# A change to a kernel

A Trainium2 kernel in raw Bass. Each change is traced through the code before it is run; then its result is given, and at the end why.

## The inputs

From the reference program:

~~~python
kernel_name = 'mk_seq_preln_d1_jaxref_r4_368b89'
~~~

The reference program's inputs, by name, type and shape:

~~~text
L0_attn_hidden_states: float32 [16, 1024, 256]
L0_attn_in_proj_w: float32 [1024, 256]
L0_attn_conv_w: float32 [512, 4]
L0_attn_conv_b: float32 [512]
L0_attn_x_proj_w: float32 [96, 512]
L0_attn_dt_proj_w: float32 [512, 64]
L0_attn_dt_proj_b: float32 [512]
L0_attn_A_log: float32 [512, 16]
L0_attn_D: float32 [512]
L0_attn_out_proj_w: float32 [256, 512]
L0_ffn_ln1_weight: float32 [256]
L0_ffn_ln1_bias: float32 [256]
L0_ffn_ln2_weight: float32 [256]
L0_ffn_ln2_bias: float32 [256]
L0_ffn_qkv_weight: float32 [512, 256]
L0_ffn_proj_weight: float32 [256, 256]
L0_ffn_router_weight: float32 [256, 8]
L0_ffn_moe_w1: float32 [8, 256, 1024]
L0_ffn_moe_w2: float32 [8, 1024, 256]
~~~

## The kernel

This version passes the check below. Parts that the changes do not touch are left out, as marked.

~~~python
from contextlib import ExitStack
import concourse.bass as bass
from concourse import mybir
F32 = mybir.dt.float32
BF16 = mybir.dt.bfloat16
I32 = mybir.dt.int32
ALU = mybir.AluOpType
ACT = mybir.ActivationFunctionType
AXX = mybir.AxisListType.X
P = 128
S, L, H = 16, 1024, 256
TOKENS = S * L
DI, NS, R, TAPS = 512, 16, 64, 4
CH = DI // P
KH = H // P
T = 512
TB = T // P
HALVES = L // T
EPS = 1e-5
# ... lines 20 to 26 stand in the diff
    def sb(self, name, shape, dtype=F32):
        return self.ctx.enter_context(self.nc.sbuf_tensor(self.prefix + name, shape, dtype))
    def ps(self, name, shape, dtype=F32):
        return self.ctx.enter_context(self.nc.psum_tensor(self.prefix + name, shape, dtype))
    def sem(self, name):
        return self.ctx.enter_context(self.nc.semaphore(self.prefix + name))
def count(block, per_block, done):
    b, half = block
    return b * (HALVES * per_block) + (half * per_block + done)
def wait(eng, sem, value):
    if isinstance(value, int) and value <= 0:
        return
    eng.wait_ge(sem, value)
def wait_apart(eng, sem, value, passed):
    if isinstance(value, int) and value <= 0:
# ... lines 42 to 48 stand in the diff
    POSITIONS = UNITS * PC
    RING = 4
    POOL_UNITS = [u for u in range(UNITS) if u % 5 in (1, 3)]
# ... lines 52 to 61 stand in the diff
            REST, REST, ("dt", 0, 1), ("out", 0, 4), ("dt", 1, 1), ("out", 1, 4), ("dt", 2, 1), REST, ("dt", 3, 1),
            REST, REST, ("z", 0, KH), ("z", 1, KH), ("z", 2, KH), ("z", 3, KH), REST, REST, REST, REST]
# ... lines 64 to 72 left out
    for kind, i, n in SIDE:
# ... lines 74 to 96 left out
    with ExitStack() as ctx:
        al = Allocator(nc, ctx, "m_")
        sb, sem = al.sb, al.sem
# ... lines 100 to 108 left out
        ident = sb("ident", [P, P])
# ... lines 110 to 135 left out
        h = sb("h", [P, RING, PC, T])
# ... lines 137 to 150 stand in the diff
        act_passed = sem("act_passed")
        x_loaded = sem("x_loaded")
# ... lines 153 to 179 left out
        summed = sem("summed")
# ... lines 181 to 188 stand in the diff
        def after(q):
            return (q[0], q[1] + 1) if q[1] < HALVES - 1 else (q[0] + 1, 0)
# ... lines 191 to 206 left out
        def _(sp):
            def wait_then(sem_, value):
                wait_apart(sp, sem_, value, sp_passed)
            def load_x(q):
                if not first(q):
                    wait_then(ln_done, count(q, 1, 0))
                sp.dma_start(xin[:], x_blocks[q[0], q[1]]).then_inc(x_loaded, 16)
# ... lines 214 to 219 left out
            def store_rows(q):
                wait_then(prep_taken, count(q, PREPS, prep_done("dbl", 0)))
                sp.dma_start(rows_bc[q[1], 0], dbl[96:96 + NS, q[1]]).then_inc(rows_stored, 16)
                sp.dma_start(rows_bc[q[1], 1], dbl[R:R + NS, q[1]]).then_inc(rows_stored, 16)
            def load_b(q, u):
# ... lines 225 to 227 left out
                sp.dma_start(bb[:, u % RING], rows_bc[q[1], 0, u % NS].partition_broadcast(P)).then_inc(b_loaded[u % RING], 16)
            def load_c(q, k):
# ... lines 230 to 234 left out
                sp.dma_start(cb[:, k % 2], rows_bc[q[1], 1, POOL_UNITS[k] % NS].partition_broadcast(P)).then_inc(c_loaded[k % 2], 16)
            load_x((0, 0))
            for dst, src in ((w_in[:], w["in_T"].rearrange("(k p) e -> p k e", p=P)),
# ... lines 238 to 242 left out
                sp.dma_start(dst, src).then_inc(s_weights, 16)
            sp.wait_ge(s_const, 7)
            w_xT = w["x_T"].rearrange("(c p) e -> p c e", p=P)
# ... lines 246 to 252 stand in the diff
            def body(b, last):
                for half in range(HALVES):
                    q = (b, half)
                    ends = last and half == HALVES - 1
                    for u in range(UNITS):
                        if u + RING - 1 < UNITS or not ends:
                            load_b(*unit_at(q, u + RING - 1))
                        to, later = unit_at(q, u + 2)
                        if later in POOL_UNITS and not (ends and to is not q):
                            load_c(to, POOL_UNITS.index(later))
                        if first(q) and u + 1 in POOL_UNITS and u == 0:
                            load_c(q, 0)
                        if u == 0 and not last:
# ... lines 266 to 273 stand in the diff
                            store_result(before(q))
            sequences(sp, body)
            g = (S - 1, HALVES - 1)
# ... lines 277 to 287 stand in the diff
            nc.gpsimd.memset(ident[:], 0.0).then_inc(s_const, 1)
# ... lines 289 to 292 left out
            nc.gpsimd.affine_select(out=ident[:], in_=ident[:], compare_op=ALU.not_equal, fill=1.0,
                                    base=0, pattern=[[-1, P]], channel_multiplier=1).then_inc(s_const, 1)
            for part, row in enumerate((0, 32, 64)):
                pool.wait_ge(s_const, 8 + part)
                nc.gpsimd.affine_select(out=pick[:], in_=pick[:], compare_op=ALU.not_equal, fill=1.0,
                                        base=-row, pattern=[[-1, NS], [0, P]], channel_multiplier=1).then_inc(s_const, 1)
            def inverse_deviation(q):
                wait(pool, stats_done, count(q, 2, 2))
                wait(pool, ln_done, count(q, 1, 0))
                nc.gpsimd.tensor_tensor(rstd[:], moments[:, :, 1], eps[:], ALU.add).then_inc(rstd_done, 1)
                nc.gpsimd.tensor_tensor(shift[:], moments[:, :, 0], minus_one[:], ALU.mult).then_inc(rstd_done, 1)
# ... lines 304 to 306 left out
                nc.gpsimd.tensor_tensor(shift[:], shift[:], rstd[:], ALU.mult).then_inc(rstd_done, 1)
            def du_part(q, part):
                cs = slice(part * PC, (part + 1) * PC)
                wait(pool, delta_done, count(q, CH, (part + 1) * PC))
                nc.gpsimd.tensor_tensor(du[:, q[1], cs], delta[:, q[1], cs], xc[:, q[1], cs], ALU.mult).then_inc(du_done, 1)
# ... lines 312 to 335 left out
            def body(b, last):
                for half in range(HALVES):
                    q = (b, half)
                    ends = last and half == HALVES - 1
                    for u in range(UNITS):
                        if u in DU_AT and not ends:
                            du_part(after(q), DU_AT.index(u))
                        if u + 2 < UNITS or not ends:
                            make_dbu(*unit_at(q, u + 2))
                        to, earlier = unit_at(q, u - 1)
                        if earlier in POOL_UNITS and not (first(q) and u == 0):
                            weigh_state(to, earlier)
                        if u == STATS_AT // PC + 2 and not last:
                            inverse_deviation(after(after(q)))
# ... lines 350 to 456 left out
            def body(b, last):
                for half in range(HALVES):
                    scan_block((b, half), last and half == HALVES - 1, not last)
# ... lines 460 to 564 left out
            def body(b, last):
                for half in range(HALVES):
                    scan_block((b, half), last and half == HALVES - 1, not last)
# ... lines 568 to 576 left out
        def _(pe):
# ... lines 578 to 653 left out
            def sum_unit(q, u):
# ... lines 655 to 666 left out
                ins.then_inc(summed, 1)
# ... lines 668 to 684 left out
            def body(b, last):
                for half in range(HALVES):
                    scan_block((b, half), last and half == HALVES - 1)
# ... lines 688 to 691 left out
            for k, (kind, i) in enumerate(out_uses):
# ... lines 693 to 699 stand in the diff
    PAIR = HEADS // KV
    GROUPS = PLACES // GL
    SP2 = S // GROUPS
    ITEMS = BLOCKS * GROUPS
    COLS = GL * PAIR * S
    SEGS = COLS // S
    X_RING, RES_RING, SIDE_BANKS = 4, 3, 4
# ... lines 707 to 711 left out
    RESIDUAL, PROJ, STATS2, NORM2, ROUTER = 21, 22, 23, 24, 26
    STEPS = ITEMS + ROUTER
    def items(step, lag):
        k = step - lag
        return (k,) if 0 <= k < ITEMS else ()
    side_order = []
    for step in range(STEPS):
        for kind, lag in (("router", ROUTER), ("norm", FRONT), ("proj", PROJ), ("q", FRONT), ("kv", FRONT),
                          ("back", TURN_BACK), ("norm2", NORM2)):
            side_order += [(kind, k) for k in items(step, lag)]
    side_index = {use: n for n, use in enumerate(side_order)}
    with ExitStack() as ctx:
        al = Allocator(nc, ctx, "a_")
        sb, sem = al.sb, al.sem
# ... lines 726 to 729 left out
        ident = sb("ident", [P, P])
# ... lines 731 to 747 left out
        xT = sb("xT", [P, 2, KH, SP2 * P])
# ... lines 749 to 768 left out
        n2_sb = sb("n2", [P, 2, SP2, H])
# ... lines 770 to 775 left out
        s_w = sem("weights")
        s_const = sem("const")
        cleared = sem("cleared")
        x_loaded = [sem("x_loaded%d" % r) for r in range(X_RING)]
# ... lines 780 to 804 left out
        n2_done = sem("n2_done")
# ... lines 806 to 813 stand in the diff
        def group(k):
# ... lines 815 to 819 left out
        def turns(k, ring, n=1):
            return 16 * n * (k // ring + 1)
        @block.sync
        def _(sp):
            def load_x(k):
                b, s = part(k)
                wait(sp, n1_done, k - X_RING + 1)
                sp.dma_start(xa[:, k % X_RING], x1_b[b][:, s]).then_inc(x_loaded[k % X_RING], 16)
            def place_keys(k):
# ... lines 829 to 831 left out
                for g in range(KV):
                    rows = slice(g * HD, (g + 1) * HD)
                    sp.dma_start(kx[rows, k % 2, g], kT[rows, b % 2, l]).then_inc(k_placed[k % 2], 16)
# ... lines 835 to 876 left out
        def _(pool):
# ... lines 878 to 914 left out
            def inverse_deviation_2(k):
                wait(pool, stats2_done, 2 * k + 2)
                wait(pool, n2_done, k - 1)
                nc.gpsimd.tensor_tensor(rs2[:, k % 2], moments2[:, k % 2, :, 1], eps[:], ALU.add).then_inc(rs2_done, 1)
                pool.wait_ge(rs2_done, MADE_BY_POOL_2 * k + 1)
                nc.gpsimd.tensor_tensor(rs2[:, k % 2], rs2[:, k % 2], minus_half[:], ALU.pow).then_inc(rs2_done, 1)
            def place_values(k):
                wait(pool, v_turned, k + 1)
                wait(pool, out_made, k - 1)
                for g in range(KV):
                    rows = slice(g * S, (g + 1) * S)
# ... lines 926 to 937 stand in the diff
            act.wait_ge(s_const, 8)
            def normalise(k):
                wait(act, rs_done, MADE_BY_POOL * (k + 1))
                wait(act, norm_made, k - 1)
                for s in range(SP2):
                    ins = nc.scalar.activation(n1[:, k % 2, s], xa[:, k % X_RING, s], ACT.Identity,
                                               scale=rr[:, k % 2, s:s + 1], bias=shift_n[:, k % 2, s:s + 1])
# ... lines 945 to 953 left out
            def take_q(k):
# ... lines 955 to 958 left out
                nc.scalar.activation(qT[:, b % 2, :, s], bank, ACT.Copy, scale=HD ** -0.5).then_inc(q_taken, 1)
# ... lines 960 to 1109 left out
        def _(pe):
# ... lines 1111 to 1193 left out
            for step in range(STEPS):
# ... lines 1195 to 1209 left out
                for k in items(step, TURN_BACK):
# ... lines 1211 to 1220 stand in the diff
        raw = sb("raw", [P, B, S, E])
        prob = sb("prob", [P, TILES, E])
        best = [sb("best0", [P, TILES, E]), sb("best1", [P, TILES, E])]
        work = sb("work", [P, TILES, E])
        rank = sb("rank", [P, TILES, E])
        chosen = sb("chosen", [P, TILES, E])
        top = sb("top", [P, TOPK, TILES])
# ... lines 1228 to 1267 stand in the diff
                nc.tensor.matmul(within[:, part].rearrange("p t e -> p (t e)"), earlier[:],
                                 chosen[:, part].rearrange("p t e -> p (t e)"), start=True, stop=True)
                ins = nc.tensor.matmul(total[:, part].rearrange("p t e -> p (t e)"), ones[:],
                                       chosen[:, part].rearrange("p t e -> p (t e)"), start=True, stop=True)
            ins.then_inc(counted, 1)
        @block.vector
        def _(dve):
            n = [0]
            def after_last(ins):
                n[0] += 1
                ins.then_inc(step, 1)
                dve.wait_ge(step, n[0])
            def per_token(x):
                return x.unsqueeze(2).to_broadcast([P, TILES, E])
# ... lines 1282 to 1292 stand in the diff
            after_last(tt(prob[:], prob[:], per_token(line[:]), ALU.mult))
            for k in range(TOPK):
                after_last(nc.vector.reduce_max(top[:, k], prob[:], axis=AXX))
# ... lines 1296 to 1299 left out
                if k == 0:
                    after_last(nc.vector.scalar_tensor_tensor(out=prob[:], in0=best[0][:], scalar=-2.0, in1=prob[:],
                                                              op0=ALU.mult, op1=ALU.add))
            after_last(tt(chosen[:], best[0][:], best[1][:], ALU.add))
            after_last(tt(line[:], top[:, 0], top[:, 1], ALU.add))
# ... lines 1305 to 1316 stand in the diff
            after_last(tt(rank[:], rank[:], per_expert(first_slot[:]), ALU.add))
            for k in range(TOPK):
                after_last(tt(prob[:], best[k][:], work[:], ALU.mult))
# ... lines 1320 to 1595 stand in the diff
    from concourse.bass_utils import run_bass_kernel_spmd as _run
# ... lines 1597 to 1600 left out
    arrays = {
# ... lines 1602 to 1609 left out
        "qkv_T": qkv.transpose(1, 0, 2, 3).reshape(4 * P, H).T,
        "proj_T": proj.transpose(1, 0, 2, 3).reshape(2 * P, H),
# ... lines 1612 to 1624 stand in the diff
~~~

## The check

Each version is built for the chip and then run in the instruction-level simulator with its race detector on. The run must end, and the outputs must be finite and agree with the reference within bounds. A version can fail by a data race, a semaphore race, a deadlock, NaN or inf, wrong values, a read of memory that it has not written, or a refusal by the build. The simulator fills memory that was never written with NaN and refuses most reads of bytes that still belong to an earlier tile.

## Change 1, to the kernel above

~~~diff
--- before.py
+++ after.py
@@ -20,7 +20,9 @@
 HEADS, KV, HD = 16, 8, 16
 EXPERTS, TOPK, FFN = 8, 2, 1024
 CAP = 5120
-SLOTS = EXPERTS * CAP
+SB = 256
+NB = (TOKENS * TOPK + EXPERTS * (SB - 1)) // SB
+COLS = NB * SB // P
 class Allocator:
     def __init__(self, nc, ctx, prefix):
         self.nc, self.ctx, self.prefix = nc, ctx, prefix
@@ -42,7 +44,7 @@
         return
     eng.wait_ge(sem, value)
     eng.sem_inc(passed, 1)
-def mamba_stage(nc, x, w, x1, rows_bc, slot_rows, slot_out):
+def mamba_stage(nc, x, w, x1, rows_bc):
     PASSES, SIDE_BANKS = 2, 3
     PC = CH // PASSES
     UNITS = PASSES * NS
@@ -52,10 +54,6 @@
     VECTOR_UNITS = [u for u in range(UNITS) if u not in POOL_UNITS]
     PU, VU = len(POOL_UNITS), len(VECTOR_UNITS)
     GATE_AT = 4
-    ZEROS = 1296
-    CLEARED_AT = (6, 16)
-    ROWS_CLEARED = len(CLEARED_AT) * S * HALVES * P * ZEROS // H
-    assert SLOTS <= ROWS_CLEARED <= slot_rows.shape[0]
     REST = (None, 0, 1)
     SIDE = [("xnT", 0, 1), ("xnT", 1, 1), REST, ("x", 0, KH), ("x", 1, KH), REST, ("conv", 0, TAPS), ("x", 2, KH),
             ("conv", 1, TAPS), ("x", 3, KH), ("conv", 2, TAPS), REST, ("conv", 3, TAPS), REST, REST, ("dbl", 0, CH),
@@ -137,14 +135,12 @@
         prod = sb("prod", [P, RING, PC, T])
         h_end = sb("h_end", [P, UNITS, PC])
         xres = sb("xres", [P, TB, H])
-        zeros = sb("zeros", [P, ZEROS])
         decay = al.ps("decay", [P, PC, T])
         c_bank = al.ps("c_bank", [P, T])
         y_bank = al.ps("y_bank", [P, PC, T])
         side_bank = al.ps("side", [P, SIDE_BANKS, T])
         s_weights = sem("weights")
         s_const = sem("const")
-        cleared, dump_cleared = sem("cleared"), sem("dump_cleared")
         s_a = sem("a")
         s_diag = sem("diag")
         dve_passed, sp_passed = sem("dve_passed"), sem("sp_passed")
@@ -181,8 +177,6 @@
         end_saved = sem("end_saved")
         x_blocks = x.rearrange("s (h j p) m -> s h p j m", h=HALVES, p=P)
         x1_blocks = x1.rearrange("s (h j p) m -> s h p j m", h=HALVES, p=P)
-        cleared_rows = slot_rows[0:ROWS_CLEARED, :].rearrange("r m -> (r m)").rearrange(
-            "(s h n p z) -> s h n p z", h=HALVES, n=len(CLEARED_AT), p=P, z=ZEROS)
         block = ctx.enter_context(nc.Block())
         def before(q):
             return (q[0], q[1] - 1) if q[1] else (q[0] - 1, HALVES - 1)
@@ -246,7 +240,6 @@
             for col, src in ((0, slice(0, R)), (R, slice(R + NS, R + 2 * NS)), (96, slice(R, R + NS))):
                 sp.dma_start(w_x[:, :, col:col + src.stop - src.start], w_xT[:, :, src]).then_inc(s_weights, 16)
             load_x((0, 1))
-            sp.dma_start(slot_out[SLOTS:SLOTS + P, :], zeros[:, 0:H]).then_inc(dump_cleared, 16)
             store_rows((0, 0))
             for u in range(RING - 1):
                 load_b((0, 0), u)
@@ -266,8 +259,6 @@
                             load_x(after(after(q)))
                         if u == 1 and not first(q):
                             load_residual(before(q))
-                        if u in CLEARED_AT:
-                            sp.dma_start(cleared_rows[q[0], half, CLEARED_AT.index(u)], zeros[:]).then_inc(cleared, 16)
                         if u == STORE_ROWS_AT and not ends:
                             store_rows(after(q))
                         if u == UNITS - 3 and not first(q):
@@ -277,11 +268,8 @@
             load_residual(g)
             store_result(g)
             sp.wait_ge(x1_stored, 16 * S * HALVES)
-            sp.wait_ge(cleared, 16 * len(CLEARED_AT) * S * HALVES)
-            sp.wait_ge(dump_cleared, 16)
         @block.gpsimd
         def _(pool):
-            nc.gpsimd.memset(zeros[:], 0.0)
             nc.gpsimd.memset(minus_half[:], -0.5).then_inc(s_const, 1)
             nc.gpsimd.memset(minus_one[:], -1.0).then_inc(s_const, 1)
             nc.gpsimd.memset(eps[:], EPS).then_inc(s_const, 1)
@@ -693,7 +681,7 @@
                 wait(pe, out_taken, count(before(q), OUTS, OUTS))
                 for piece in range(4):
                     fill(q, kind, i, piece, 4)
-def attention_stage(nc, x1, w, base, n2, logits):
+def attention_stage(nc, x1, w, out, n2, logits):
     PLACES = P
     BLOCKS = L // PLACES
     GL = 16
@@ -806,8 +794,8 @@
         norm2_made, norm2_taken = sem("norm2_made"), sem("norm2_taken")
         router_made, router_taken = sem("router_made"), sem("router_taken")
         x1_b = x1.rearrange("s (b p) m -> b p s m", p=P)
-        base_b = base.rearrange("s (b p) m -> b p s m", p=P)
-        n2_b = n2.rearrange("s (b p) m -> b p s m", p=P)
+        base_b = out[0:TOKENS].rearrange("(s b p) m -> b p s m", s=S, p=P)
+        n2_b = n2.rearrange("(s b p) m -> b p s m", s=S, p=P)
         block = ctx.enter_context(nc.Block())
         def part(k):
             return k // GROUPS, slice(k % GROUPS * SP2, (k % GROUPS + 1) * SP2)
@@ -926,12 +914,12 @@
                     nc.gpsimd.dma_start(vbd[rows, k % 2, g], vtr[rows, k % 2, g % 2]).then_inc(v_placed[k % 2], 16)
             pool.wait_ge(s_const, 8)
             for step in range(STEPS):
+                for k in items(step, STATS2):
+                    inverse_deviation_2(k)
                 for k in items(step, STATS):
                     inverse_deviation(k)
                 for k in items(step, VDIAG):
                     place_values(k)
-                for k in items(step, STATS2):
-                    inverse_deviation_2(k)
         @block.scalar
         def _(act):
             act.wait_ge(s_w, 16 * 4)
@@ -1211,10 +1199,12 @@
                     turn_back(k)
                 for k in items(step, NORM2):
                     turn_norm("norm2", k, n2_sb, n2_done, norm2_made)
-def routing_stage(nc, logits, slot_of, weight_of):
+def routing_stage(nc, logits, info, weight_row):
     TILES = TOKENS // P
     B = L // P
     E = EXPERTS
+    STEPS = CAP // SB
+    SCATTERS_OPEN = 16
     with ExitStack() as ctx:
         al = Allocator(nc, ctx, "r_")
         sb, sem = al.sb, al.sem
@@ -1228,40 +1218,78 @@
         line = sb("line", [P, TILES])
         kept = sb("kept", [P, TOPK, TILES])
         slot_f = sb("slot_f", [P, TOPK, TILES])
+        place = sb("place", [P, TOPK, TILES])
+        slot_of = sb("slot_of", [P, TOPK, TILES], I32)
+        entry = sb("entry", [P, TOPK, TILES, 2])
+        token_i = sb("token_i", [P, TILES], I32)
+        empty_i = sb("empty_i", [P, 1], I32)
+        empty = sb("empty", [P, COLS, 2])
         desc = sb("desc", [P, E])
-        first_slot = sb("first_slot", [P, E])
         ones = sb("ones", [P, P])
         earlier = sb("earlier", [P, P])
+        block_i = sb("block_i", [P, NB], I32)
+        step_i = sb("step_i", [P, STEPS], I32)
+        row_i = sb("row_i", [P, 1], I32)
+        block_f = sb("block_f", [P, NB])
+        step_f = sb("step_f", [P, STEPS])
+        row_f = sb("row_f", [P, 1])
+        counts = sb("counts", [P, E])
+        over = sb("over", [P, E, STEPS])
+        blocks_of = sb("blocks_of", [P, E])
+        blocks_to = sb("blocks_to", [P, E])
+        first_slot = sb("first_slot", [P, E])
+        passed_e = sb("passed_e", [P, NB, E])
+        expert_f = sb("expert_f", [P, NB])
         within = al.ps("within", [P, TILES, E])
         total = al.ps("total", [P, TILES, E])
         loaded = sem("loaded")
         const = sem("const")
+        emptied = sem("emptied")
         step = sem("step")
         exped = sem("exped")
         counted = sem("counted")
-        CONST = 3 + 2 * E
-        STEP_CHOSEN = 19
+        listed = sem("listed")
+        scattered = sem("scattered")
+        CONST = 8 + E
+        STEP_EMPTY, STEP_CHOSEN = 3, 27
         block = ctx.enter_context(nc.Block())
         @block.sync
         def _(sp):
-            sp.dma_start(raw[:], logits.rearrange("b p s e -> p b s e")).then_inc(loaded, 16)
+            sp.dma_start(raw[:], logits.rearrange("b p s e -> b p (s e)").rearrange("b p z -> p b z")).then_inc(loaded, 16)
+            sp.wait_ge(step, STEP_EMPTY)
+            sp.dma_start(info.rearrange("(p c) z -> p (c z)", p=P), empty[:].rearrange("p c z -> p (c z)")).then_inc(emptied, 16)
         @block.gpsimd
         def _(pool):
+            nc.gpsimd.memset(empty[:], 0.0).then_inc(const, 1)
+            nc.gpsimd.iota(empty_i[:], pattern=[[0, 1]], base=TOKENS, channel_multiplier=1).then_inc(const, 1)
+            nc.gpsimd.iota(token_i[:], pattern=[[P, TILES]], base=0, channel_multiplier=1).then_inc(const, 1)
+            nc.gpsimd.iota(block_i[:], pattern=[[1, NB]], base=0, channel_multiplier=0).then_inc(const, 1)
+            nc.gpsimd.iota(step_i[:], pattern=[[SB, STEPS]], base=0, channel_multiplier=0).then_inc(const, 1)
+            nc.gpsimd.iota(row_i[:], pattern=[[0, 1]], base=0, channel_multiplier=1).then_inc(const, 1)
+            for e in range(E):
+                nc.gpsimd.memset(desc[:, e:e + 1], float(E - e)).then_inc(const, 1)
             nc.gpsimd.memset(ones[:], 1.0).then_inc(const, 1)
             nc.gpsimd.memset(earlier[:], 1.0).then_inc(const, 1)
-            for e in range(E):
-                nc.gpsimd.memset(desc[:, e:e + 1], float(E - e)).then_inc(const, 1)
-                nc.gpsimd.memset(first_slot[:, e:e + 1], float(e * CAP)).then_inc(const, 1)
-            pool.wait_ge(const, 2)
+            pool.wait_ge(const, CONST)
             nc.gpsimd.affine_select(out=earlier[:], in_=earlier[:], compare_op=ALU.is_gt, fill=0.0,
                                     base=0, pattern=[[1, P]], channel_multiplier=-1).then_inc(const, 1)
+            pool.wait_ge(listed, 1)
+            pool.wait_ge(emptied, 16)
+            for n in range(TILES * TOPK):
+                tile, k = n // TOPK, n % TOPK
+                if n >= SCATTERS_OPEN:
+                    pool.wait_ge(scattered, 16 * (n - SCATTERS_OPEN + 1))
+                nc.gpsimd.indirect_dma_start(
+                    info, bass.IndirectOffsetOnAxis(ap=slot_of[:, k, tile:tile + 1], axis=0),
+                    entry[:, k, tile], None, bounds_check=P * COLS - 1, oob_is_err=False).then_inc(scattered, 16)
+            pool.wait_ge(scattered, 16 * TILES * TOPK)
         @block.scalar
         def _(act):
-            act.wait_ge(step, 3)
+            act.wait_ge(step, 11)
             nc.scalar.activation(prob[:], prob[:], ACT.Exp).then_inc(exped, 1)
         @block.tensor
         def _(pe):
-            pe.wait_ge(const, CONST)
+            pe.wait_ge(const, CONST + 1)
             pe.wait_ge(step, STEP_CHOSEN)
             for half in range(2):
                 part = slice(half * TILES // 2, (half + 1) * TILES // 2)
@@ -1282,11 +1310,21 @@
             def per_expert(x):
                 return x.unsqueeze(1).to_broadcast([P, TILES, E])
             tt = nc.vector.tensor_tensor
-            dve.wait_ge(const, CONST)
+            dve.wait_ge(const, CONST + 1)
+            after_last(nc.vector.tensor_copy(row_f[:], empty_i[:]))
+            after_last(nc.vector.tensor_scalar(empty[:, :, 0], empty[:, :, 0], row_f[:], None, ALU.add))
+            after_last(nc.vector.tensor_copy(row_f[:], row_i[:]))
+            assert n[0] == STEP_EMPTY
+            for k in range(TOPK):
+                after_last(nc.vector.tensor_copy(entry[:, k, :, 0], token_i[:]))
+            after_last(nc.vector.tensor_copy(block_f[:], block_i[:]))
+            after_last(nc.vector.tensor_copy(step_f[:], step_i[:]))
+            after_last(nc.vector.memset(kept[:], 0.0))
             dve.wait_ge(loaded, 16)
             after_last(nc.vector.tensor_copy(prob[:].rearrange("p (s b) e -> p b s e", b=B), raw[:]))
             after_last(nc.vector.reduce_max(line[:], prob[:], axis=AXX))
             after_last(tt(prob[:], prob[:], per_token(line[:]), ALU.subtract))
+            assert n[0] == 11
             dve.wait_ge(exped, 1)
             after_last(nc.vector.reduce_sum(line[:], prob[:], axis=AXX))
             after_last(nc.vector.reciprocal(line[:], line[:]))
@@ -1305,12 +1343,19 @@
             assert n[0] == STEP_CHOSEN, n
             after_last(nc.vector.reciprocal(line[:], line[:]))
             for k in range(TOPK):
-                after_last(tt(top[:, k], top[:, k], line[:], ALU.mult))
+                after_last(tt(entry[:, k, :, 1], top[:, k], line[:], ALU.mult))
             dve.wait_ge(counted, 1)
             for e in range(E):
                 ins = nc.vector.tensor_tensor_scan(rank[:, :, e], ones[:, 0:TILES], total[:, :, e], 0.0,
                                                    ALU.mult, ALU.add)
             after_last(ins)
+            after_last(nc.vector.tensor_scalar(counts[:], rank[:, TILES - 1], float(CAP), None, ALU.min))
+            after_last(tt(over[:], counts[:].unsqueeze(2).to_broadcast([P, E, STEPS]),
+                          step_f[:].unsqueeze(1).to_broadcast([P, E, STEPS]), ALU.is_gt))
+            after_last(nc.vector.reduce_sum(blocks_of[:], over[:], axis=AXX))
+            after_last(nc.vector.tensor_tensor_scan(blocks_to[:], ones[:, 0:E], blocks_of[:], 0.0, ALU.mult, ALU.add))
+            after_last(tt(first_slot[:], blocks_to[:], blocks_of[:], ALU.subtract))
+            after_last(nc.vector.tensor_scalar(first_slot[:], first_slot[:], float(SB), None, ALU.mult))
             after_last(tt(rank[:], rank[:], total[:], ALU.subtract))
             after_last(tt(rank[:], rank[:], within[:], ALU.add))
             after_last(nc.vector.tensor_scalar(work[:], rank[:], float(CAP), None, ALU.is_lt))
@@ -1320,276 +1365,177 @@
                 after_last(nc.vector.reduce_sum(kept[:, k], prob[:], axis=AXX))
                 after_last(tt(prob[:], best[k][:], rank[:], ALU.mult))
                 after_last(nc.vector.reduce_sum(slot_f[:, k], prob[:], axis=AXX))
-            after_last(tt(weight_of[:], top[:], kept[:], ALU.mult))
-            after_last(nc.vector.scalar_tensor_tensor(out=slot_f[:], in0=slot_f[:], scalar=float(-SLOTS), in1=kept[:],
+            after_last(nc.vector.tensor_copy(slot_of[:], slot_f[:]))
+            after_last(nc.vector.tensor_scalar(slot_of[:], slot_of[:], P - 1, None, ALU.bitwise_and))
+            after_last(nc.vector.tensor_scalar(place[:], slot_of[:], COLS - 1.0 / P, None, ALU.mult))
+            after_last(nc.vector.scalar_tensor_tensor(out=slot_f[:], in0=slot_f[:], scalar=1.0 / P, in1=place[:],
+                                                      op0=ALU.mult, op1=ALU.add))
+            after_last(nc.vector.scalar_tensor_tensor(out=slot_f[:], in0=slot_f[:], scalar=float(-P * COLS), in1=kept[:],
                                                       op0=ALU.add, op1=ALU.mult))
-            after_last(nc.vector.tensor_scalar(slot_f[:], slot_f[:], float(SLOTS), None, ALU.add))
-            after_last(nc.vector.tensor_copy(slot_of[:], slot_f[:]))
-def in_pairs(eng, body):
-    body(0)
-    with eng.Fori(1, S // 2 - 1) as pair:
-        body(pair)
-    body(S // 2 - 1)
-def dispatch_stage(nc, n2, slot_of, slot_rows):
-    B = L // P
-    with ExitStack() as ctx:
-        al = Allocator(nc, ctx, "d_")
-        rows = al.sb("rows", [P, 2, B, H])
-        index = al.sb("index", [P, 2, TOPK, B], I32)
-        loaded = [al.sem("loaded0"), al.sem("loaded1")]
-        scattered = [al.sem("scattered0"), al.sem("scattered1")]
-        indexed = al.sem("indexed")
-        passed, passed_pool = al.sem("passed"), al.sem("passed_pool")
-        PER_S = 16 * TOPK * B
-        block = ctx.enter_context(nc.Block())
-        @block.sync
-        def _(sp):
-            def body(pair):
-                for half in range(2):
-                    wait_apart(sp, scattered[half], pair * PER_S, passed)
-                    sp.dma_start(rows[:, half], n2.rearrange("s (b p) m -> s p b m", p=P)[2 * pair + half]).then_inc(loaded[half], 16)
-            in_pairs(sp, body)
-        @block.vector
-        def _(dve):
-            def body(pair):
-                for half in range(2):
-                    wait(dve, scattered[half], pair * PER_S)
-                    col = pair * (2 * B) + half * B
-                    nc.vector.tensor_copy(index[:, half], slot_of[:, :, bass.ds(col, B)]).then_inc(indexed, 1)
-            in_pairs(dve, body)
-        @block.gpsimd
-        def _(pool):
-            def body(pair):
-                for half in range(2):
-                    wait(pool, loaded[half], pair * 16 + 16)
-                    wait_apart(pool, indexed, pair * 2 + (half + 1), passed_pool)
-                    for b in range(B):
-                        for k in range(TOPK):
-                            nc.gpsimd.indirect_dma_start(
-                                slot_rows, bass.IndirectOffsetOnAxis(ap=index[:, half, k, b:b + 1], axis=0),
-                                rows[:, half, b], None, bounds_check=SLOTS - 1, oob_is_err=False).then_inc(scattered[half], 16)
-            in_pairs(pool, body)
-            for half in range(2):
-                pool.wait_ge(scattered[half], S // 2 * PER_S)
-def expert_stage(nc, w, slot_rows, slot_out):
-    SB = 512
-    BLOCKS = CAP // SB
+            after_last(nc.vector.tensor_scalar(slot_f[:], slot_f[:], float(P * COLS), None, ALU.add))
+            nc.vector.tensor_copy(slot_of[:], slot_f[:]).then_inc(listed, 1)
+            after_last(tt(passed_e[:], blocks_to[:].unsqueeze(1).to_broadcast([P, NB, E]),
+                          block_f[:].unsqueeze(2).to_broadcast([P, NB, E]), ALU.is_le))
+            after_last(nc.vector.reduce_sum(expert_f[:], passed_e[:], axis=AXX))
+            after_last(nc.vector.tensor_scalar(expert_f[:], expert_f[:], float(E - 1), float(P), ALU.min, ALU.mult))
+            after_last(nc.vector.tensor_scalar(expert_f[:], expert_f[:], row_f[:], None, ALU.add))
+            after_last(nc.vector.tensor_copy(weight_row[:], expert_f[:]))
+def expert_stage(nc, w, n2, info, weight_row, out):
     FC = FFN // P
-    Y_START, T_START = 2 + 2 * BLOCKS, 4
+    J = SB // P
+    W_RING, X_RING, Y_RING, T_RING, U_RING = 3, 3, 3, 2, 4
+    PER_U = 512 // SB
+    UG = FC // PER_U
     with ExitStack() as ctx:
         al = Allocator(nc, ctx, "e_")
         sb, sem = al.sb, al.sem
-        w1 = sb("w1", [P, 2, KH, FFN])
-        w2 = sb("w2", [P, 2, FC, H])
+        w1 = sb("w1", [P, W_RING, KH, FFN])
+        w2 = sb("w2", [P, W_RING, FC, H])
         ln2 = sb("ln2", [P, 4, KH])
         ident = sb("ident", [P, P])
-        xe = sb("xe", [P, 2, 4, H])
+        listing = sb("listing", [P, COLS, 2])
+        token = sb("token", [P, COLS], I32)
+        xe = sb("xe", [P, X_RING, J, H])
         xT = sb("xT", [P, 2, KH, SB])
         a = sb("a", [P, 2, FC, SB])
-        ye = sb("ye", [P, 2, 4, H])
-        tbank = al.ps("tbank", [P, 2, SB])
-        ubank = al.ps("ubank", [P, 2, SB])
-        ybank = al.ps("ybank", [P, 2, 4, H])
-        ln_loaded = sem("ln_loaded")
-        w_loaded = [sem("w_loaded0"), sem("w_loaded1")]
-        x_loaded = [sem("x_loaded0"), sem("x_loaded1")]
+        ye = sb("ye", [P, Y_RING, J, H])
+        tbank = al.ps("tbank", [P, T_RING, KH, SB])
+        ubank = al.ps("ubank", [P, U_RING, PER_U, SB])
+        ybank = al.ps("ybank", [P, 2, J, H])
+        ln_loaded, listed = sem("ln_loaded"), sem("listed")
+        token_made = sem("token_made")
         const = sem("const")
-        t_made, t_free = sem("t_made"), sem("t_free")
+        w_loaded = [sem("w_loaded%d" % r) for r in range(W_RING)]
+        x_loaded = [sem("x_loaded%d" % r) for r in range(X_RING)]
+        t_made, t_taken = sem("t_made"), sem("t_taken")
         u_made, u_taken = sem("u_made"), sem("u_taken")
-        y_made, y_free = sem("y_made"), sem("y_free")
-        y_stored, ye_free = sem("y_stored"), sem("ye_free")
-        sp_passed = sem("sp_passed")
-        pool_passed, pe_passed = sem("pool_passed"), sem("pe_passed")
-        x_b = slot_rows.rearrange("(n j p) m -> n p j m", j=4, p=P)
-        y_b = slot_out[0:SLOTS, :].rearrange("(n j p) m -> n p j m", j=4, p=P)
-        w1_e = w["w1"].rearrange("e (k p) f -> e p k f", p=P)
-        w2_e = w["w2"].rearrange("e (c p) m -> e p c m", p=P)
+        y_made, y_taken = sem("y_made"), sem("y_taken")
+        added = sem("added")
         block = ctx.enter_context(nc.Block())
-        def each_block(eng, body, expert=None):
-            with eng.Fori(0, EXPERTS // 2) as pair:
-                for half in range(2):
-                    if expert:
-                        expert(pair, half)
-                    with eng.Fori(0, BLOCKS // 2) as two:
-                        for sub in range(2):
-                            body(pair * BLOCKS + two + half * (BLOCKS // 2), half, sub)
+        def turns(n, ring, each):
+            return 16 * each * (n // ring + 1)
         @block.sync
         def _(sp):
+            sp.dma_start(listing[:].rearrange("p c z -> p (c z)"),
+                         info.rearrange("(p c) z -> p (c z)", p=P)).then_inc(listed, 16)
             sp.dma_start(ln2[:], w["ln_vecs"]).then_inc(ln_loaded, 16)
-            sp.dma_start(xe[:, 0], x_b[0]).then_inc(x_loaded[0], 16)
-            def weights(pair, half):
-                e = pair * 2 + half
-                wait_apart(sp, y_free, e * BLOCKS + (Y_START - BLOCKS), sp_passed)
-                sp.dma_start(w1[:, half], w1_e[e]).then_inc(w_loaded[half], 16)
-                sp.dma_start(w2[:, half], w2_e[e]).then_inc(w_loaded[half], 16)
-            def body(m, half, sub):
-                n = m * 2 + sub
-                wait_apart(sp, t_free, n * 2 + T_START, sp_passed)
-                sp.dma_start(xe[:, 1 - sub], x_b[n + 1]).then_inc(x_loaded[1 - sub], 16)
-            each_block(sp, body, weights)
         @block.gpsimd
         def _(pool):
+            def load_weights(n):
+                wait(pool, y_made, n - W_RING + 1)
+                r = n % W_RING
+                for dst, src in ((w1, w["w1"]), (w2, w["w2"])):
+                    nc.gpsimd.indirect_dma_start(
+                        dst[:, r].rearrange("p k f -> p (k f)"), None, src,
+                        bass.IndirectOffsetOnAxis(ap=weight_row[:, n:n + 1], axis=0)).then_inc(w_loaded[r], 16)
+            def gather_rows(n):
+                wait(pool, t_made, n - X_RING + 1)
+                for j in range(J):
+                    col = n * J + j
+                    nc.gpsimd.indirect_dma_start(
+                        xe[:, n % X_RING, j], None, n2, bass.IndirectOffsetOnAxis(ap=token[:, col:col + 1], axis=0),
+                        bounds_check=TOKENS - 1, oob_is_err=False).then_inc(x_loaded[n % X_RING], 16)
+            def add_rows(n):
+                wait(pool, y_taken, n + 1)
+                wait(pool, added, 16 * J * n)
+                for j in range(J):
+                    col = n * J + j
+                    nc.gpsimd.indirect_dma_start(
+                        out, bass.IndirectOffsetOnAxis(ap=token[:, col:col + 1], axis=0),
+                        ye[:, n % Y_RING, j], None, compute_op=ALU.add).then_inc(added, 16)
+            load_weights(0)
+            nc.gpsimd.memset(xe[:], 0.0).then_inc(const, 1)
             nc.gpsimd.memset(ident[:], 0.0).then_inc(const, 1)
-            pool.wait_ge(const, 1)
+            pool.wait_ge(const, 2)
             nc.gpsimd.affine_select(out=ident[:], in_=ident[:], compare_op=ALU.not_equal, fill=1.0,
                                     base=0, pattern=[[-1, P]], channel_multiplier=1).then_inc(const, 1)
-            pool.sem_inc(ye_free, 2)
-            def body(m, half, sub):
-                n = m * 2 + sub
-                wait_apart(pool, y_free, n + (Y_START + 1), pool_passed)
-                nc.gpsimd.dma_start(y_b[n], ye[:, sub]).then_inc(y_stored, 16)
-                wait(pool, y_stored, n * 16 + 16)
-                pool.sem_inc(ye_free, 1)
-            each_block(pool, body)
+            pool.wait_ge(token_made, 1)
+            gather_rows(0)
+            load_weights(1)
+            gather_rows(1)
+            for n in range(NB):
+                if n + 2 < NB:
+                    gather_rows(n + 2)
+                    load_weights(n + 2)
+                if n >= 1:
+                    add_rows(n - 1)
+            add_rows(NB - 1)
+            pool.wait_ge(added, 16 * J * NB)
         @block.scalar
         def _(act):
             act.wait_ge(ln_loaded, 16)
-            act.sem_inc(t_free, T_START)
-            act.sem_inc(u_taken, 2)
-            def take_rows(n, sub):
+            def take_rows(n):
+                wait(act, t_made, n + 1)
                 for k in range(KH):
-                    wait(act, t_made, n * 2 + (k + 1))
-                    nc.scalar.activation(xT[:, sub, k], tbank[:, k], ACT.Identity, scale=ln2[:, 2, k:k + 1],
-                                         bias=ln2[:, 3, k:k + 1]).then_inc(t_free, 1)
-            take_rows(0, 0)
-            def body(m, half, sub):
-                n = m * 2 + sub
-                for c in range(FC):
-                    wait(act, u_made, n * FC + (c + 1))
-                    nc.scalar.activation(a[:, sub, c], ubank[:, c % 2], ACT.Gelu).then_inc(u_taken, 1)
-                take_rows(n + 1, 1 - sub)
-            each_block(act, body)
+                    ins = nc.scalar.activation(xT[:, n % 2, k], tbank[:, n % T_RING, k], ACT.Identity, scale=ln2[:, 2, k:k + 1],
+                                               bias=ln2[:, 3, k:k + 1])
+                ins.then_inc(t_taken, 1)
+            take_rows(0)
+            for n in range(NB):
+                wait(act, y_made, n - 1)
+                for g in range(UG):
+                    wait(act, u_made, n * UG + g + 1)
+                    nc.scalar.activation(a[:, n % 2, g * PER_U:(g + 1) * PER_U], ubank[:, (n * UG + g) % U_RING],
+                                         ACT.Gelu).then_inc(u_taken, 1)
+                if n + 1 < NB:
+                    take_rows(n + 1)
         @block.vector
         def _(dve):
-            dve.sem_inc(y_free, Y_START)
-            def body(m, half, sub):
-                n = m * 2 + sub
+            dve.wait_ge(listed, 16)
+            nc.vector.tensor_copy(token[:], listing[:, :, 0]).then_inc(token_made, 1)
+            for n in range(NB):
                 wait(dve, y_made, n + 1)
-                wait(dve, ye_free, n + 1)
-                nc.vector.tensor_copy(ye[:, sub], ybank[:, sub]).then_inc(y_free, 1)
-            each_block(dve, body)
+                wait(dve, added, 16 * J * (n - Y_RING + 1))
+                for j in range(J):
+                    col = n * J + j
+                    ins = nc.vector.tensor_scalar(ye[:, n % Y_RING, j], ybank[:, n % 2, j], listing[:, col, 1:2], None, ALU.mult)
+                ins.then_inc(y_taken, 1)
         @block.tensor
         def _(pe):
-            pe.wait_ge(const, 2)
-            def turn_rows(n, turn, sub):
-                wait(pe, x_loaded[sub], turn * 16 + 16)
+            pe.wait_ge(const, 3)
+            def turn_rows(n):
+                wait(pe, x_loaded[n % X_RING], turns(n, X_RING, J))
+                wait(pe, t_taken, n - T_RING + 1)
                 for k in range(KH):
-                    wait(pe, t_free, n * 2 + (k + T_START - 1))
-                    for j in range(4):
-                        ins = nc.tensor.transpose(tbank[:, k, j * P:(j + 1) * P], xe[:, sub, j, k * P:(k + 1) * P], ident[:])
-                    ins.then_inc(t_made, 1)
-            turn_rows(0, 0, 0)
-            def weights(pair, half):
-                wait_apart(pe, w_loaded[half], pair * 32 + 32, pe_passed)
-            def body(m, half, sub):
-                n = m * 2 + sub
-                wait(pe, t_free, n * 2 + (T_START + 2))
-                for c in range(FC):
-                    wait(pe, u_taken, n * FC + (c + 1))
-                    for k in range(KH):
-                        ins = nc.tensor.matmul(ubank[:, c % 2], w1[:, half, k, c * P:(c + 1) * P], xT[:, sub, k],
-                                               start=(k == 0), stop=(k == KH - 1))
+                    for j in range(J):
+                        ins = nc.tensor.transpose(tbank[:, n % T_RING, k, j * P:(j + 1) * P],
+                                                  xe[:, n % X_RING, j, k * P:(k + 1) * P], ident[:])
+                ins.then_inc(t_made, 1)
+            turn_rows(0)
+            for n in range(NB):
+                r = n % W_RING
+                wait(pe, w_loaded[r], turns(n, W_RING, 2))
+                wait(pe, t_taken, n + 1)
+                for g in range(UG):
+                    wait(pe, u_taken, n * UG + g - U_RING + 1)
+                    for i in range(PER_U):
+                        c = g * PER_U + i
+                        for k in range(KH):
+                            ins = nc.tensor.matmul(ubank[:, (n * UG + g) % U_RING, i], w1[:, r, k, c * P:(c + 1) * P],
+                                                   xT[:, n % 2, k], start=(k == 0), stop=(k == KH - 1))
                     ins.then_inc(u_made, 1)
-                turn_rows(n + 1, m + sub, 1 - sub)
-                wait(pe, u_taken, n * FC + (FC + 2))
-                wait(pe, y_free, n + (Y_START - 1))
-                for j in range(4):
+                if n + 1 < NB:
+                    turn_rows(n + 1)
+                wait(pe, u_taken, (n + 1) * UG)
+                wait(pe, y_taken, n - 1)
+                for j in range(J):
                     for c in range(FC):
-                        ins = nc.tensor.matmul(ybank[:, sub, j], a[:, sub, c, j * P:(j + 1) * P], w2[:, half, c],
+                        ins = nc.tensor.matmul(ybank[:, n % 2, j], a[:, n % 2, c, j * P:(j + 1) * P], w2[:, r, c],
                                                start=(c == 0), stop=(c == FC - 1))
                 ins.then_inc(y_made, 1)
-            each_block(pe, body, weights)
-def combine_stage(nc, base, slot_out, slot_of, weight_of, out):
-    B = L // P
-    with ExitStack() as ctx:
-        al = Allocator(nc, ctx, "c_")
-        rows = al.sb("rows", [P, 2, B, H])
-        got = al.sb("got", [P, 2, TOPK, B, H])
-        index = al.sb("index", [P, 2, TOPK, B], I32)
-        weight = al.sb("weight", [P, 2, TOPK, B])
-        loaded = [al.sem("loaded0"), al.sem("loaded1")]
-        gathered = [al.sem("gathered0"), al.sem("gathered1")]
-        stored = [al.sem("stored0"), al.sem("stored1")]
-        indexed, first_added, summed = al.sem("indexed"), al.sem("first_added"), al.sem("summed")
-        sp_passed, pool_passed, act_passed = al.sem("sp_passed"), al.sem("pool_passed"), al.sem("act_passed")
-        PER_S = 16 * TOPK * B
-        base_s = base.rearrange("s (b p) m -> s p b m", p=P)
-        out_s = out.rearrange("s (b p) m -> s p b m", p=P)
-        block = ctx.enter_context(nc.Block())
-        @block.sync
-        def _(sp):
-            def body(pair):
-                for half in range(2):
-                    wait_apart(sp, stored[half], pair * 16, sp_passed)
-                    sp.dma_start(rows[:, half], base_s[2 * pair + half]).then_inc(loaded[half], 16)
-            in_pairs(sp, body)
-        @block.scalar
-        def _(act):
-            def body(pair):
-                for half in range(2):
-                    wait_apart(act, summed, pair * 2 + (half + 1), act_passed)
-                    nc.scalar.dma_start(out_s[2 * pair + half], rows[:, half]).then_inc(stored[half], 16)
-            in_pairs(act, body)
-            for half in range(2):
-                act.wait_ge(stored[half], 16 * S // 2)
-        @block.gpsimd
-        def _(pool):
-            def body(pair):
-                for half in range(2):
-                    wait(pool, summed, pair * 2 + (half - 1))
-                    wait_apart(pool, indexed, pair * 4 + 2 * (half + 1), pool_passed)
-                    for b in range(B):
-                        for k in range(TOPK):
-                            nc.gpsimd.indirect_dma_start(
-                                got[:, half, k, b], None, slot_out,
-                                bass.IndirectOffsetOnAxis(ap=index[:, half, k, b:b + 1], axis=0)).then_inc(gathered[half], 16)
-            in_pairs(pool, body)
-        @block.vector
-        def _(dve):
-            def take_index(pair, half):
-                wait(dve, gathered[half], pair * PER_S)
-                wait(dve, summed, pair * 2 + (half - 1))
-                col = pair * (2 * B) + half * B
-                nc.vector.tensor_copy(index[:, half], slot_of[:, :, bass.ds(col, B)]).then_inc(indexed, 1)
-                nc.vector.tensor_copy(weight[:, half], weight_of[:, :, bass.ds(col, B)]).then_inc(indexed, 1)
-            def body(pair, ahead):
-                for half in range(2):
-                    wait(dve, loaded[half], pair * 16 + 16)
-                    wait(dve, gathered[half], pair * PER_S + PER_S)
-                    wait(dve, indexed, pair * 4 + 2 * (half + 1))
-                    for k in range(TOPK):
-                        if k:
-                            wait(dve, first_added, pair * 2 + (half + 1))
-                        for b in range(B):
-                            ins = nc.vector.scalar_tensor_tensor(
-                                out=rows[:, half, b], in0=got[:, half, k, b], scalar=weight[:, half, k, b:b + 1],
-                                in1=rows[:, half, b], op0=ALU.mult, op1=ALU.add)
-                        ins.then_inc(summed if k else first_added, 1)
-                    if ahead:
-                        take_index(pair + 1, half)
-            for half in range(2):
-                take_index(0, half)
-            with dve.Fori(0, S // 2 - 1) as pair:
-                body(pair, True)
-            body(S // 2 - 1, False)
 def build(nc, t, out):
     def scratch(name, shape):
         return nc.dram_tensor(name, shape, F32, kind="Internal").ap()
     x1 = scratch("x1", (S, L, H))
-    base = scratch("base", (S, L, H))
-    n2 = scratch("n2", (S, L, H))
+    n2 = scratch("n2", (TOKENS, H))
     logits = scratch("logits", (L // P, P, S, EXPERTS))
-    slot_rows = scratch("slot_rows", (SLOTS + 512, H))
-    slot_out = scratch("slot_out", (SLOTS + P, H))
+    info = scratch("info", (P * COLS, 2))
     rows_bc = scratch("rows_bc", (HALVES, 2, NS, T))
-    mamba_stage(nc, t["x"], t, x1, rows_bc, slot_rows, slot_out)
-    attention_stage(nc, x1, t, base, n2, logits)
-    with nc.sbuf_tensor("slot_of", [P, TOPK, TOKENS // P], I32) as slot_of, \
-            nc.sbuf_tensor("weight_of", [P, TOPK, TOKENS // P], F32) as weight_of:
-        routing_stage(nc, logits, slot_of, weight_of)
-        dispatch_stage(nc, n2, slot_of, slot_rows)
-        expert_stage(nc, t, slot_rows, slot_out)
-        combine_stage(nc, base, slot_out, slot_of, weight_of, out)
+    mamba_stage(nc, t["x"], t, x1, rows_bc)
+    attention_stage(nc, x1, t, out, n2, logits)
+    with nc.sbuf_tensor("weight_row", [P, NB], I32) as weight_row:
+        routing_stage(nc, logits, info, weight_row)
+        expert_stage(nc, t, n2, info, weight_row, out)
 def kernel(**inputs):
     import numpy as _np
     import concourse.bacc as _bacc
@@ -1612,13 +1558,13 @@
         "router": g[f + "router_weight"],
         "ln_vecs": _np.stack([g[f + n] for n in ("ln1_weight", "ln1_bias", "ln2_weight", "ln2_bias")]
                              ).reshape(4, KH, P).transpose(2, 0, 1),
-        "w1": g[f + "moe_w1"],
-        "w2": g[f + "moe_w2"],
+        "w1": g[f + "moe_w1"].reshape(EXPERTS, KH, P, FFN).transpose(0, 2, 1, 3).reshape(EXPERTS * P, KH * FFN),
+        "w2": g[f + "moe_w2"].reshape(EXPERTS, FFN // P, P, H).transpose(0, 2, 1, 3).reshape(EXPERTS * P, FFN // P * H),
     }
     arrays = {k: _np.ascontiguousarray(a) for k, a in arrays.items()}
     nc = _bacc.Bacc("TRN2", target_bir_lowering=False, num_devices=1)
     t = {k: nc.dram_tensor("in_" + k, a.shape, F32, kind="ExternalInput").ap() for k, a in arrays.items()}
-    out = nc.dram_tensor("out", (S, L, H), F32, kind="ExternalOutput").ap()
+    out = nc.dram_tensor("out", (TOKENS + P, H), F32, kind="ExternalOutput").ap()
     build(nc, t, out)
     r = _run(nc, [{"in_" + k: a for k, a in arrays.items()}], core_ids=[0])
-    return r.results[0]["out"]
+    return r.results[0]["out"][:TOKENS].reshape(S, L, H)
~~~

### Trace

1. Hunks in order.
 - Constants: SLOTS goes; SB=256, NB=(32768+2040)//256=135, COLS=270.
 - Mamba: `zeros`, `cleared`, `dump_cleared`, the clearing DMAs and their waits go.
 - Attention: base rows are stored into `out[0:TOKENS]`, n2 becomes (TOKENS, H), and `inverse_deviation_2` moves first in the pool step.
 - Routing: builds a list `info` [34560, 2] and `weight_row`; new sems `emptied`, `listed`, `scattered`.
 - Dispatch and combine go.
 - Expert: unrolled over 135 blocks, with gathered weights and rows and scatter-add into `out`.
 - Host: w1/w2 relaid out; `out` gets P extra rows.

2. Mamba counts. The removed memset of `zeros` carried no increment, so `sp.wait_ge(s_const, 7)` and `8 + part` keep their meaning. Both removed sems lose their increments and waits together. Nothing printed reads `zeros` afterwards.

3. Attention pool order. `inverse_deviation_2(k)` at step k+23 waits `stats2_done` 2k+2. Could the vector engine need this step's `place_values` before producing it? Its step order is left out, so no cycle can be shown. Its inputs come from lags 21 and 22, earlier steps. No fault follows from the printed lines.

4. Routing const. empty 1, five iotas to 6, eight desc to 14, ones 15, earlier 16. CONST=8+8=16 and the affine_select makes 17; the vector and tensor engines wait for 17. Closed.

5. Routing step counts. row_f, empty, row_f give 3 = STEP_EMPTY. Two entry copies 5, block_f 6, step_f 7, kept 8, prob 9, max 10, subtract 11, matching the assert and `act.wait_ge(step, 11)`. The old count was 3 here and 19 at the choice; 19+8=27=STEP_CHOSEN. Closed.

6. Logits load. The source becomes [128, 8, 128] while `raw[:]` is [128, 8, 16, 8]. Element counts agree (16384 per 16 partitions' worth, 1024 per partition) and the order (s e) agrees with raw's layout. Whether the builder insists on equal ranks is not stated by the Trainium skill; a small risk remains.

7. Slot arithmetic. Let slot s=300: s & 127 = 44; place = 44*(270-1/128) = 11879.65625; 300/128 = 2.34375; sum 11882 = 44*270+2. That is partition 44, column 2 of `listing`. The largest product, 34559*127, is below 2^24, so fp32 is exact. A dropped token has kept=0 and lands at 34560, above bounds 34559, hence is skipped. The `bitwise_and` runs on int32 in and out, so the raw-bit rule holds.

8. Block counts. `over` counts thresholds 0,256,...,4864 below the count, which is the ceiling; its sum is at most 135. `rank` is compared with CAP before `first_slot` is added. Each stage is followed by a step wait, so same-engine reads are fresh. `passed_e` gives the expert index, clamped to 7, times 128, plus p: rows 0..1023 of the reshaped weights. The host layout puts p as row and (k f) as column, agreeing with the `w1[:, r, k, c*P...]` reads.

9. List order. `info` is filled by SP after step 3 and pool waits `emptied` 16. `listed` comes from the last slot copy; entries precede it through step waits. Each kept entry is listed at a unique slot, so open scatters do not meet.

10. The window on `scattered`: at n=16, pool waits 16 with sixteen DMAs open; at n=17 it waits 32; at n=255 it waits 3840. Can different increments meet these? DMA completions are not FIFO by the Trainium skill's DMA page, so sixteen different DMAs can supply the first 16. Yet this wait guards no buffer: `entry` and `slot_of` are never rewritten while the scatters are open, and the last wait, 16*256, covers all. The data is therefore right; whether the detector objects to this throttle, or treats the one pool queue as ordered, is open. This is a real risk.

11. Expert space. PSUM: tbank 4096 bytes, ubank 4*2*256*4=8192, ybank 4096: 16384 in all, exactly eight banks, every ring slot one 2 KiB bank. SBUF: 24576+24576+32+512+2160+1080+6144+4096+16384+6144 = 85704 bytes. Fits.

12. PSUM rings. n=0: transposes fill tbank 0, t_made=1. Group i=n*4+g waits `u_taken` i-3; i=4 waits 1, so slot 0 was read. tbank n=2 waits t_taken 1. ybank n=2 waits y_taken 1. Two start groups share a bank sequentially; the second clears only bits and the first is already complete. Engines touching one bank are separated by these waits.

13. SBUF rings. xe: gather n waits t_made n-2, so block n-3 was turned. Weights: y_made n-2, so block n-3 is finished. `a[n%2]`: scalar waits y_made n-1. xT for n+1 is written after all u of n, which follow those of n-1 on TensorE. ye: vector waits added 32*(n-2), blocks through n-3. x_loaded turns = 32*(n//3+1), two gathers per turn; w_loaded likewise two DMAs. In the last turn n=134, r=2, wait 32*45=1440, and 45 blocks use slot 2. Closed.

14. Deadlock. Pool iteration n issues gather n+2 (needs t_made n), then weights n+2 (needs y_made n), then add n-1. Block n-1 needs gather n, issued at iteration n-2, and y_taken n-2, whose adds were issued earlier. Vector at n=3 needs added 32, from add_rows(0), issued at iteration 1. Progress at n=134: the guards stop prefetch, `add_rows(134)` follows, and the final 4320 = 16*2*135.

15. Skipped rows. Empty entries have token 16384+p. The gather bounds 16383 skip them; xe was memset to zero and waited through const 2, so it holds zero or stale finite rows. The weight is 0, so ye is 0. The add goes to out rows 16384+p, inside TOKENS+P.

16. Accumulates. `add_rows(n)` waits added 32n, so groups are serialised; a token chosen by two experts is in different blocks. The two columns of one block hold distinct real tokens. In an empty block, j=0 and j=1 both add zero to dump row 16384+p with no wait between. The DMA page says such adds can lose one another; here the addends are zero and the rows are sliced off. A detector that looks at exact addresses could report it, and the dump rows are not written by the kernel first. Their initial content depends on how the runner fills an output; the returned slice excludes them. Second real risk.

17. Weighing: arithmetic, rings, counts and progress close. Open risks are the throttle on `scattered`, the dump row adds, and the rank mismatch, none certain from the code. The riskiest new access is the scatter-add into `out`; for real rows `wait(pool, added, 16 * J * n)` closes it. The forecast is a pass with moderate confidence, a semaphore or data race report being the next likeliest outcome.

Verdict before the run: it passes the check (chance of passing: 60 in 100).

### Result

The version failed with a semaphore race.

~~~text
SemaphoreRace: Pool (I-23342) waits for semaphore $197 r_scattered >= 16, which can be met by Pool (I-23294) (incremented it to 16) and also by Pool (I-23339) (incremented it to 256): on hardware the wait may pass after either.
~~~

## Trying a fix

Step 10 found it: at n=16 the wait `r_scattered` >= 16 can be met by I-23294, which raised it to 16, or by I-23339, the sixteenth open scatter, which raised it to 256. Waiting for `16 * n` once per sixteen scatters counts every issued increment, with no new semaphore.

~~~diff
--- before.py
+++ after.py
@@ -1278,6 +1278,6 @@
             for n in range(TILES * TOPK):
                 tile, k = n // TOPK, n % TOPK
-                if n >= SCATTERS_OPEN:
-                    pool.wait_ge(scattered, 16 * (n - SCATTERS_OPEN + 1))
+                if n and n % SCATTERS_OPEN == 0:
+                    pool.wait_ge(scattered, 16 * n)
                 nc.gpsimd.indirect_dma_start(
                     info, bass.IndirectOffsetOnAxis(ap=slot_of[:, k, tile:tile + 1], axis=0),
~~~

At n=16 the wait asks for 256 and at n=240 for 3840, each the sum of all earlier increments; later scatters are issued after it. The last wait still asks for 4096, and at most sixteen scatters stay open. No space or semaphore is added. A second fault may show: both adds of an empty block touch the same unwritten dump rows of `out` without a wait between them. Chance of passing: 72 in 100.

The patched version failed with a data race.

~~~text
RaceCondition: Single-core race (core 0)
READ(out) without proper synchronization with prior op WRITE(out) that updates e_added to 720, but this READ only waited on e_added >= 704. Both are SDMA packets (numbered per (queue, engine) ring, over the whole run, in the order their producers registered them): prior is packet #916 on SWDGE queue 0 (qPoolDynamic) engine 14; current is packet #917 on SWDGE queue 0 (qPoolDynamic) engine 14: same ring (engine 14), but no packet from #916 up to (not including) #917 carries DMB, and a bit on the later packet itself orders nothing before it. Remedy: DMB on the earlier packet (or one between them) [cut]
[cut]
~~~

### A second try, on top of the first

The first fault is gone; the run shows another that it hid, the dump row risk of step 16. With J=2, 704 = 16 * 2 * 22, so `add_rows(22)` waited for every add before block 22, and its j=0 add raises `e_added` to 720. Its j=1 add reads `out` with no wait on 720. Real tokens in a block are distinct, but `empty_i` gives every column the same token TOKENS + p, so block 22 likely has a partition that is empty in both columns. Packets #916 and #917 share a ring, which does not order a read after an earlier write; the message is cut after its first remedy. The change's loop waits once per block. Moving the wait inside it, for `16 * (J * n + j)`, orders every pair of adds, whichever rows they name.

~~~diff
--- before.py
+++ after.py
@@ -1438,6 +1438,6 @@
             def add_rows(n):
                 wait(pool, y_taken, n + 1)
-                wait(pool, added, 16 * J * n)
                 for j in range(J):
+                    wait(pool, added, 16 * (J * n + j))
                     col = n * J + j
                     nc.gpsimd.indirect_dma_start(
~~~

Block 22 now waits for 704 at j=0 and 720 at j=1, each the full sum of all earlier adds, so no two accumulates are open together. The vector engine's waits and the final 4320 keep their counts, and the pool waits only for adds already issued, so no cycle arises. What remains is the unwritten start of the dump rows, which are sliced off, and a possible wrong value. Chance of passing: 85 in 100.

The patched version passed the check.

The pass confirms both cures under the checker; the patched version was not run on a chip. The last patch orders more than the fault needs: the j=1 add of a full block, whose rows are all distinct, now waits too, so an overlap is given up. The first patch had already given up the rolling window on `scattered`. Another place to mend is `empty_i` with the rows of `out`: separate dump rows per column would let both adds stay open.

## Why change 1 failed

A wait for at least a count is sure of its producers when every increment that it does not count is ordered after the wait, or after the increments that it counts. At n=16 the wait counted only the first scatter, and the other fifteen were issued before it and were not ordered after the first. The Trainium skill's DMA page supports this: completions are not FIFO, and DMAs in flight that share a semaphore can fill a count together. Before the change, the dispatch loads waited for whole sums of `PER_S`, and the next scatters on that half needed the load issued after that wait.

The second fault has its own rule. An accumulating DMA reads its destination and writes it later, and the same page asks for a wait on the earlier DMA's semaphore where two touch the same bytes. The removed combine stage gathered the rows and added them on the vector engine, so it had no such pair.

On a chip the early pass would not corrupt data (not run). `entry` and `slot_of` are not rewritten while scatters are open, the slots are distinct, and the old final wait for 4096 needs every increment. The wait only throttles. It would then bound each DMA engine's backlog less tightly; no printed line shows a descriptor limit being reached.

The trace in hindsight. Step 10 reached the exact place and numbers ("at n=16, pool waits 16 with sixteen DMAs open") and the non-FIFO rule. It then left open "whether the detector objects to this throttle, or treats the one pool queue as ordered". The check itself fails a version for a semaphore race, whatever buffer the wait guards, and the DMA page denies completion order on a queue. Harmless data therefore did not answer the question.

Step 16's second suspicion was sound, and the second run reported a race between the two adds of one block. The message names `out` but no row; that the shared row is a dump row is inferred from the code. Two columns can share a dump row in a partly filled block as well as in an empty one. The zero addends and the slice at the end did not answer the race rule either. The unwritten start of the dump rows, which step 16 also named, did not stop the patched version.

Step 7's bound holds: `COLS - 1.0 / P` is 34559/128, so the largest product is 34559*127 steps of 1/128, below 2^24 steps and exact in fp32. Step 6's "16384 per 16 partitions' worth" is oddly put but right: 1024 per partition, 131072 in all. The patched version keeps that load and passes, so the builder accepts the unequal ranks.

To carry over. When a change throttles DMAs with one running semaphore, look for increments that an awaited value leaves out. Each is safe if it is ordered after the wait or after the counted increments, as are the later adds beyond the vector engine's waits on `added`. One ordered after neither lets different DMAs meet the value, which this check reports even if the wait guards no buffer. For accumulating DMAs, compare the padding rows too: two open adds to one row race even when they add zero.
